# Retimed load slots for the weight tiles of heads groups 1 and 2 during the pipeline ramp

A Trainium2 kernel in raw Bass, reviewed for correctness before it was run.

## The reference

~~~python
import numpy as np
import jax
import jax.numpy as jnp
def _softmax(x, axis=-1):
    return jax.nn.softmax(x, axis=axis)
def _gelu(x):
    return jax.nn.gelu(x, approximate=True)
def _silu(x):
    return jax.nn.silu(x)
def _sigmoid(x):
    return jax.nn.sigmoid(x)
def _layernorm(x, axis=-1, eps=1e-05):
    m = jnp.mean(x, axis=axis, keepdims=True)
    v = jnp.var(x, axis=axis, keepdims=True)
    return (x - m) / jnp.sqrt(v + eps)
def _scatter_add(tgt, idx, src, axis=0):
    return tgt.at[idx].add(src)
def _segment_sum(src, seg, n):
    return jax.ops.segment_sum(src, seg, n)
kernel_name = 'mk_flamingo_gated_d1_seqx_r4_f1fa02'
def setup_inputs(seed: int=0):
    np.random.seed(seed)
    _w = jnp.asarray
    def _rec_inputs():
        import jax
        import jax.numpy as jnp
        _rk = jax.random.key(seed)
        x = -4.161e-06 + 1 * jax.random.normal(jax.random.fold_in(_rk, 1), (4, 512, 512), jnp.float32)
        _lenS = 512 - jax.random.randint(jax.random.fold_in(_rk, 7), (4,), 0, max(1, 512 // 4) + 1, jnp.int32)
        _lenS2 = 512 - jax.random.randint(jax.random.fold_in(_rk, 8), (4,), 0, max(1, 512 // 4) + 1, jnp.int32)
        _ctx_2048P = jax.random.normal(jax.random.fold_in(_rk, 11), (4, 16, 512), jnp.float32)
        _ctx_2048c = jax.random.dirichlet(jax.random.fold_in(_rk, 511), 0.3 * jnp.ones((16,), jnp.float32), (4, 512))
        _ctx_2048t = jnp.einsum('bsk,bkd->bsd', _ctx_2048c, _ctx_2048P)
        _ctx_2048t = _ctx_2048t * jax.lax.rsqrt(jnp.mean(jnp.square(_ctx_2048t)) + 1e-12) * 0.953939
        ctx_2048 = -0.000192764 + 0.999654 * (_ctx_2048t + 0.3 * jax.random.normal(jax.random.fold_in(_rk, 611), (4, 512, 512), jnp.float32))
        _g = jax.random.normal(jax.random.fold_in(_rk, 9001), (2, 1), jnp.float32)
        _g = jnp.sign(_g) * jnp.maximum(jnp.abs(_g), 1.0) + (_g == 0) * 1.0
        g_xattn = _g[0]
        g_ffn = _g[1]
        return (x, ctx_2048, g_xattn, g_ffn)
    x, ctx_2048, g_xattn, g_ffn = _rec_inputs()
    def _L0_xattn_setup():
        import jax, jax.numpy as jnp
        import numpy as np
        FP8_MAX = 448.0
        EPS = 1e-05
        def _fp8_roundtrip(x):
            return x.astype(jnp.float8_e4m3fn).astype(jnp.float32)
        def _div_clamp_fp8(x, scale):
            y = jnp.clip(x.astype(jnp.float32) / scale, -FP8_MAX, FP8_MAX)
            y = y.astype(jnp.bfloat16).astype(jnp.float32)
            return _fp8_roundtrip(y)
        def _ln(x, w, b):
            mu = jnp.mean(x, axis=-1, keepdims=True)
            var = jnp.mean(jnp.square(x - mu), axis=-1, keepdims=True)
            return (x - mu) * jax.lax.rsqrt(var + EPS) * w + b
        def _fp8_linear_pertensor(x, wq, w_scale, in_scale):
            xq = _div_clamp_fp8(x, in_scale)
            return jnp.einsum('bsi,oi->bso', xq * in_scale, wq) * w_scale
        def _gqa(q, k, v):
            scale = 1.0 / np.sqrt(q.shape[-1])
            scores = jnp.einsum('bsghd,btgd->bghst', q, k) * scale
            p = jax.nn.softmax(scores, axis=-1)
            return jnp.einsum('bghst,btgd->bsghd', p, v)
        key = jax.random.key(seed)
        ks = jax.random.split(key, 8)
        B, S, SC, H, NH, G, D = (2, 512, 128, 512, 16, 8, 128)
        def qw(k, out_f, in_f):
            w = jax.random.normal(k, (out_f, in_f), jnp.float32) * 0.02
            sc = jnp.max(jnp.abs(w)) / FP8_MAX
            return (_fp8_roundtrip(w / sc), sc.astype(jnp.float32))
        wq, wq_s = qw(ks[0], NH * D, H)
        wqx, wqx_s = qw(ks[1], NH * D, H)
        wk, wk_s = qw(ks[2], G * D, H)
        wv, wv_s = qw(ks[3], G * D, H)
        wproj, wp_s = qw(ks[4], H, 2 * NH * D)
        return {'hidden_states': jax.random.normal(ks[5], (B, S, H), jnp.float32), 'cond': jax.random.normal(ks[6], (B, SC, H), jnp.float32), 'ln_w': jnp.ones((H,), jnp.float32), 'ln_b': jnp.zeros((H,), jnp.float32), 'wq': wq, 'wq_scale': wq_s, 'q_in_scale': jnp.full((H,), 0.05, jnp.float32), 'wqx': wqx, 'wqx_scale': wqx_s, 'qx_in_scale': jnp.full((H,), 0.05, jnp.float32), 'wk': wk, 'wk_scale': wk_s, 'k_in_scale': jnp.full((H,), 0.05, jnp.float32), 'wv': wv, 'wv_scale': wv_s, 'v_in_scale': jnp.full((H,), 0.05, jnp.float32), 'w_kv_x': jax.random.normal(ks[7], (2 * G * D, H), jnp.float32) * 0.02, 'qln_w': jnp.ones((D,), jnp.float32), 'qln_b': jnp.zeros((D,), jnp.float32), 'kln_w': jnp.ones((D,), jnp.float32), 'kln_b': jnp.zeros((D,), jnp.float32), 'qxln_w': jnp.ones((D,), jnp.float32), 'qxln_b': jnp.zeros((D,), jnp.float32), 'kxln_w': jnp.ones((D,), jnp.float32), 'kxln_b': jnp.zeros((D,), jnp.float32), 'wproj': wproj, 'proj_w_scale': wp_s, 'proj_in_scale': jnp.asarray(0.05, jnp.float32), 'proj_smooth': jnp.full((2 * NH * D,), 0.05, jnp.float32)}
    _L0_xattn_all = _L0_xattn_setup()
    _L0_xattn_in = {k: v for k, v in _L0_xattn_all.items() if k in ('ln_w', 'ln_b', 'wq', 'wq_scale', 'q_in_scale', 'wqx', 'wqx_scale', 'qx_in_scale', 'wk', 'wk_scale', 'k_in_scale', 'wv', 'wv_scale', 'v_in_scale', 'w_kv_x', 'qln_w', 'qln_b', 'kln_w', 'kln_b', 'qxln_w', 'qxln_b', 'kxln_w', 'kxln_b', 'wproj', 'proj_w_scale', 'proj_in_scale', 'proj_smooth')}
    del _L0_xattn_all
    def _L0_ffn_setup():
        import jax, jax.numpy as jnp
        import numpy as np
        EPS = 1e-05
        def _quant_weight(w):
            scale = jnp.clip(jnp.mean(jnp.abs(w)), EPS, None)
            wq = jnp.clip(jnp.round(w / scale), -1.0, 1.0) * scale
            return w + jax.lax.stop_gradient(wq - w)
        def _quant_act(x):
            scale = 127.0 / jnp.clip(jnp.max(jnp.abs(x), axis=-1, keepdims=True), EPS, None)
            xq = jnp.clip(jnp.round(x * scale), -128.0, 127.0) / scale
            return x + jax.lax.stop_gradient(xq - x)
        def bitlinear(x, w):
            return jnp.einsum('btc,oc->bto', _quant_act(x), _quant_weight(w))
        key = jax.random.key(seed)
        k1, k2, k3 = jax.random.split(key, 3)
        B, T, C, F = (2, 1024, 512, 2048)
        x = jax.random.normal(k1, (B, T, C), dtype=jnp.float32)
        w_gate_up = jax.random.normal(k2, (2 * F, C), dtype=jnp.float32) * 0.02
        w_down = jax.random.normal(k3, (C, F), dtype=jnp.float32) * 0.02
        return {'x': x, 'w_gate_up': w_gate_up, 'w_down': w_down}
    _L0_ffn_all = _L0_ffn_setup()
    _L0_ffn_in = {k: v for k, v in _L0_ffn_all.items() if k in ('w_gate_up', 'w_down')}
    del _L0_ffn_all
    return {'x': x, 'ctx_2048': ctx_2048, 'g_xattn': g_xattn, 'g_ffn': g_ffn, 'L0_xattn_ln_w': _L0_xattn_in['ln_w'], 'L0_xattn_ln_b': _L0_xattn_in['ln_b'], 'L0_xattn_wq': _L0_xattn_in['wq'], 'L0_xattn_wq_scale': _L0_xattn_in['wq_scale'], 'L0_xattn_q_in_scale': _L0_xattn_in['q_in_scale'], 'L0_xattn_wqx': _L0_xattn_in['wqx'], 'L0_xattn_wqx_scale': _L0_xattn_in['wqx_scale'], 'L0_xattn_qx_in_scale': _L0_xattn_in['qx_in_scale'], 'L0_xattn_wk': _L0_xattn_in['wk'], 'L0_xattn_wk_scale': _L0_xattn_in['wk_scale'], 'L0_xattn_k_in_scale': _L0_xattn_in['k_in_scale'], 'L0_xattn_wv': _L0_xattn_in['wv'], 'L0_xattn_wv_scale': _L0_xattn_in['wv_scale'], 'L0_xattn_v_in_scale': _L0_xattn_in['v_in_scale'], 'L0_xattn_w_kv_x': _L0_xattn_in['w_kv_x'], 'L0_xattn_qln_w': _L0_xattn_in['qln_w'], 'L0_xattn_qln_b': _L0_xattn_in['qln_b'], 'L0_xattn_kln_w': _L0_xattn_in['kln_w'], 'L0_xattn_kln_b': _L0_xattn_in['kln_b'], 'L0_xattn_qxln_w': _L0_xattn_in['qxln_w'], 'L0_xattn_qxln_b': _L0_xattn_in['qxln_b'], 'L0_xattn_kxln_w': _L0_xattn_in['kxln_w'], 'L0_xattn_kxln_b': _L0_xattn_in['kxln_b'], 'L0_xattn_wproj': _L0_xattn_in['wproj'], 'L0_xattn_proj_w_scale': _L0_xattn_in['proj_w_scale'], 'L0_xattn_proj_in_scale': _L0_xattn_in['proj_in_scale'], 'L0_xattn_proj_smooth': _L0_xattn_in['proj_smooth'], 'L0_ffn_w_gate_up': _L0_ffn_in['w_gate_up'], 'L0_ffn_w_down': _L0_ffn_in['w_down']}
def reference(x, ctx_2048, g_xattn, g_ffn, L0_xattn_ln_w, L0_xattn_ln_b, L0_xattn_wq, L0_xattn_wq_scale, L0_xattn_q_in_scale, L0_xattn_wqx, L0_xattn_wqx_scale, L0_xattn_qx_in_scale, L0_xattn_wk, L0_xattn_wk_scale, L0_xattn_k_in_scale, L0_xattn_wv, L0_xattn_wv_scale, L0_xattn_v_in_scale, L0_xattn_w_kv_x, L0_xattn_qln_w, L0_xattn_qln_b, L0_xattn_kln_w, L0_xattn_kln_b, L0_xattn_qxln_w, L0_xattn_qxln_b, L0_xattn_kxln_w, L0_xattn_kxln_b, L0_xattn_wproj, L0_xattn_proj_w_scale, L0_xattn_proj_in_scale, L0_xattn_proj_smooth, L0_ffn_w_gate_up, L0_ffn_w_down):
    import jax
    import jax.numpy as jnp
    def _L0_xattn_ref(hidden_states, cond, ln_w, ln_b, wq, wq_scale, q_in_scale, wqx, wqx_scale, qx_in_scale, wk, wk_scale, k_in_scale, wv, wv_scale, v_in_scale, w_kv_x, qln_w, qln_b, kln_w, kln_b, qxln_w, qxln_b, kxln_w, kxln_b, wproj, proj_w_scale, proj_in_scale, proj_smooth):
        import jax, jax.numpy as jnp
        import numpy as np
        FP8_MAX = 448.0
        EPS = 1e-05
        def _fp8_roundtrip(x):
            return x.astype(jnp.float8_e4m3fn).astype(jnp.float32)
        def _div_clamp_fp8(x, scale):
            y = jnp.clip(x.astype(jnp.float32) / scale, -FP8_MAX, FP8_MAX)
            y = y.astype(jnp.bfloat16).astype(jnp.float32)
            return _fp8_roundtrip(y)
        def _ln(x, w, b):
            mu = jnp.mean(x, axis=-1, keepdims=True)
            var = jnp.mean(jnp.square(x - mu), axis=-1, keepdims=True)
            return (x - mu) * jax.lax.rsqrt(var + EPS) * w + b
        def _fp8_linear_pertensor(x, wq, w_scale, in_scale):
            xq = _div_clamp_fp8(x, in_scale)
            return jnp.einsum('bsi,oi->bso', xq * in_scale, wq) * w_scale
        def _gqa(q, k, v):
            scale = 1.0 / np.sqrt(q.shape[-1])
            scores = jnp.einsum('bsghd,btgd->bghst', q, k) * scale
            p = jax.nn.softmax(scores, axis=-1)
            return jnp.einsum('bghst,btgd->bsghd', p, v)
        b, s, _ = hidden_states.shape
        sc = cond.shape[1]
        d = qln_w.shape[0]
        nh = wq.shape[0] // d
        g = wk.shape[0] // d
        hpg = nh // g
        ln_out = _ln(hidden_states, ln_w, ln_b)
        q = _fp8_linear_pertensor(ln_out, wq, wq_scale, q_in_scale).reshape(b, s, g, hpg, d)
        q = _ln(q, qln_w, qln_b)
        k = _fp8_linear_pertensor(ln_out, wk, wk_scale, k_in_scale).reshape(b, s, g, d)
        k = _ln(k, kln_w, kln_b)
        v = _fp8_linear_pertensor(ln_out, wv, wv_scale, v_in_scale).reshape(b, s, g, d)
        core = _gqa(q, k, v).reshape(b, s, nh * d)
        qx = _fp8_linear_pertensor(ln_out, wqx, wqx_scale, qx_in_scale).reshape(b, s, g, hpg, d)
        qx = _ln(qx, qxln_w, qxln_b)
        kvx = jnp.einsum('bsi,oi->bso', cond, w_kv_x)
        kx, vx = jnp.split(kvx, 2, axis=-1)
        kx = _ln(kx.reshape(b, sc, g, d), kxln_w, kxln_b)
        vx = vx.reshape(b, sc, g, d)
        xout = _gqa(qx, kx, vx).reshape(b, s, nh * d)
        cat = jnp.concatenate([core, xout], axis=-1)
        catq = _div_clamp_fp8(cat, proj_smooth)
        return jnp.einsum('bsi,oi->bso', catq, wproj) * (proj_in_scale * proj_w_scale)
    def _L0_ffn_ref(x, w_gate_up, w_down):
        import jax, jax.numpy as jnp
        import numpy as np
        EPS = 1e-05
        def _quant_weight(w):
            scale = jnp.clip(jnp.mean(jnp.abs(w)), EPS, None)
            wq = jnp.clip(jnp.round(w / scale), -1.0, 1.0) * scale
            return w + jax.lax.stop_gradient(wq - w)
        def _quant_act(x):
            scale = 127.0 / jnp.clip(jnp.max(jnp.abs(x), axis=-1, keepdims=True), EPS, None)
            xq = jnp.clip(jnp.round(x * scale), -128.0, 127.0) / scale
            return x + jax.lax.stop_gradient(xq - x)
        def bitlinear(x, w):
            return jnp.einsum('btc,oc->bto', _quant_act(x), _quant_weight(w))
        h = bitlinear(x, w_gate_up)
        a, b = jnp.split(h, 2, axis=-1)
        h = jax.nn.silu(a) * b
        return bitlinear(h, w_down)
    x = x + jnp.tanh(g_xattn[0]) * _L0_xattn_ref(_layernorm(x, axis=-1), ctx_2048, L0_xattn_ln_w, L0_xattn_ln_b, L0_xattn_wq, L0_xattn_wq_scale, L0_xattn_q_in_scale, L0_xattn_wqx, L0_xattn_wqx_scale, L0_xattn_qx_in_scale, L0_xattn_wk, L0_xattn_wk_scale, L0_xattn_k_in_scale, L0_xattn_wv, L0_xattn_wv_scale, L0_xattn_v_in_scale, L0_xattn_w_kv_x, L0_xattn_qln_w, L0_xattn_qln_b, L0_xattn_kln_w, L0_xattn_kln_b, L0_xattn_qxln_w, L0_xattn_qxln_b, L0_xattn_kxln_w, L0_xattn_kxln_b, L0_xattn_wproj, L0_xattn_proj_w_scale, L0_xattn_proj_in_scale, L0_xattn_proj_smooth)
    x = x + jnp.tanh(g_ffn[0]) * _L0_ffn_ref(_layernorm(x, axis=-1), L0_ffn_w_gate_up, L0_ffn_w_down)
    return x
_drawn_inputs = setup_inputs
def setup_inputs(seed=0):
    import zlib
    import numpy as np
    out = dict(_drawn_inputs(seed))
    spreads = {'L0_xattn_ln_w': (1.0, 0.6),
     'L0_xattn_ln_b': (0.0, 0.1),
     'L0_xattn_q_in_scale': (0.05000000074505806, 0.6),
     'L0_xattn_qx_in_scale': (0.05000000074505806, 0.6),
     'L0_xattn_k_in_scale': (0.05000000074505806, 0.6),
     'L0_xattn_v_in_scale': (0.05000000074505806, 0.6),
     'L0_xattn_qln_w': (1.0, 0.6),
     'L0_xattn_qln_b': (0.0, 0.8),
     'L0_xattn_kln_w': (1.0, 0.6),
     'L0_xattn_kln_b': (0.0, 0.8),
     'L0_xattn_qxln_w': (1.0, 0.6),
     'L0_xattn_qxln_b': (0.0, 0.8),
     'L0_xattn_kxln_w': (1.0, 0.6),
     'L0_xattn_kxln_b': (0.0, 0.8),
     'L0_xattn_proj_smooth': (0.05000000074505806, 0.2)}
    factors = {}
    for name, (base, spread) in spreads.items():
        noise = np.random.default_rng([zlib.crc32(name.encode()), seed]).standard_normal(out[name].shape)
        drawn = base * np.exp(spread * noise) if base else spread * noise
        out[name] = jnp.asarray(drawn.astype(out[name].dtype))
    for name, factor in factors.items():
        out[name] = (out[name] * factor).astype(out[name].dtype)
    return out
~~~

## The kernel before

This version passed the check below.

Parts that the change does not touch are left out, as marked.

~~~python
from contextlib import ExitStack
import concourse.bass as bass
from concourse import mybir
ALU = mybir.AluOpType
ACT = mybir.ActivationFunctionType
AX = mybir.AxisListType.X
F32 = mybir.dt.float32
F16 = mybir.dt.float16
BF16 = mybir.dt.bfloat16
U16 = mybir.dt.uint16
RMAX = bass.bass_isa.ReduceOp.max
EPS = 1e-5
MAGIC = 12582912.0
NB, S, DM, D, NG = 4, 512, 512, 128, 8
NT = NB * 4
NIT = NB * NG
SLOTS = 16
NSLOT = NIT * SLOTS
NHC = NIT * 4
VSCALE = 2.0 ** -14
PSCALE = 2.0 ** 11
HEAD_VEC = [0, 0, 1, 1, 2, 3]
HEAD_ORDER = [0, 4, 1, 5, 2, 3]
RATIO_OF = [0, 0, 1, 1, 2, 3]
FIRST, PAST = -26, NSLOT + 20
PVLAG = 9
PVS = ((0,), (1, 2), (3,), ())
GEMM_AT = 9
TILES = ((0, 0), (0, 1), (1, 0), (1, 1), (2, 0), (2, 1), (3, 0), (3, 1))
HEADS_AT = (10, 12, 14, 16, 18, 22)
FACTORS_AT = 6
TILE_LOAD = (-8, -4, -3, -1, -13, -12)
RAMP_LOAD = (-27, -26, -25, -20, -20, -19)
W0_AT = -22
PREP = {"mean": 2, "near": 3, "far": 4, "hi": 5, "lo": 6}
KV_AT = {"spread": 3, "whole": 4, "fac": 5}
KV_PREP = {"part": 2, "mid": 6, "hi": 7, "lo": 8}
STORE_W = 10
POOL_HI = 2
ACT_NORM = 2 * 4
WG_AT, CAT_AT, X2_AT = (444, 490), (474, 498), 507
RAMP = -4
OUT_AT = {"clip": 17, "field": 18, "step": 19, "add": 20, "sub": (21, 23), "store": 26}
JOBS_FROM, TERN_FROM = 92, 309
SCALE_AT = {"sum": 303, "whole": 308, "fac": 309}
FLAG_AT = {"sum": 306, "whole": 324, "fac": 325}
X_AT = {
    "load": (1, 2, 3, 4),
    "stats": (6, 8, 9, 10),
    "rstd": (10,),
    "norm": (13, 14, 15, 16),
    "turn": (19, 24, 35, 51),
    "ctx": (62, 63, 64, 65),
    "quant": tuple(range(62, 102)),
    "bound": (70, 72, 74, 76),
    "cxp": (82,),
    "cxs": (83,),
    "cxw": (84,),
    "cxf": (85,),
    "mid": (90, 92, 94, 96),
    "parts": (104, 104, 104, 104),
}
EARLY = (0, 8, 16, 24, 31)
SPLIT = (23, 29)
COLS = [(0, 256, 0), (256, 512, 1), (512, 640, 2), (640, 768, 3)]
def tiles_at(n, step=0):
    it, j = divmod(n - GEMM_AT + 2 * SLOTS, SLOTS)
    return [(it, *TILES[j // 2])] if j % 2 == step and 0 <= it < NIT else []
def heads_at(n):
    out = []
    for o in range(6):
        it, j = divmod(n - HEADS_AT[o] + SLOTS, SLOTS)
        if j == 0 and 0 <= it < NIT:
            out.append((it, o))
    return out
def place_of(it, t):
    return it * 6 + (t if it < 2 else (t + 2) % 6)
def load_slot(it, t):
    return RAMP_LOAD[t] if it == 1 else (it - 2) * SLOTS + TILE_LOAD[t]
def tiles_of(n, after):
    return [(it, t) for it in range(1, NG) for t in (4, 5, 0, 1, 2, 3) if load_slot(it, t) == n - after]
def prep_at(n, what):
    return [(it, t) for it, t in tiles_of(n, PREP[what]) if t < 4]
def kv_prep_at(n, what):
    return [(it, t) for it, t in tiles_of(n, KV_PREP[what]) if t >= 4]
def kv_at(n, what):
    return [it for it in range(1, NG) if n == load_slot(it, 4) + KV_AT[what]]
def x_steps(n, what):
    b, at = divmod(n, NG * SLOTS)
    if not 0 <= b < NB - 1:
        return []
    return [(b + 1, t) for t, when in enumerate(X_AT[what]) if when == at]
def out_at(n):
    hc, t = divmod(n - PVLAG, 4)
    return [hc] if 0 <= hc < NHC and t == 2 else []
def pairs_at(n, when):
    pair, j = divmod(n - when, 8)
    return [pair] if j == 0 and 0 <= pair < NHC // 2 else []
def stored(pairs, i):
    return 16 * ((pairs - i + 2) // 3)
SUMS = [("sum", "wgu", j, j) for j in range(32)] + [("sum", "wd", j, 32 + j) for j in range(16)]
SPLITS = [("split", "wp", j, j) for j in range(32)]
JOBS = [t for i in range(16) for t in SUMS[3 * i:3 * i + 3] + SPLITS[2 * i:2 * i + 2]]
JOBS += [("scale", None, 0, 0)]
JOBS += [("tern", "wgu", j, j) for j in range(32)] + [("tern", "wd", j, 32 + j) for j in range(16)]
K0 = 6 * NG
LAST_SPLIT = max(m for m, job in enumerate(JOBS) if job[0] == "split")
LAST_SUM = max(m for m, job in enumerate(JOBS) if job[0] == "sum")
def job_slots():
    scale = JOBS.index(("scale", None, 0, 0))
    at = {JOBS_FROM + m * 8 // 3: m for m in range(scale)}
    at.update({TERN_FROM + (m - scale) * 8 // 3: m for m in range(scale, len(JOBS))})
    at[JOBS_FROM - 4] = -1
    return at
JOB_AT = job_slots()
def job_tables():
    value, before = {}, {}
    count = {}
    store, summed = {}, {}
    def up(name, m):
        count[name] = count.get(name, 0) + (16 if name.startswith(("l_st", "raw")) else 1)
        value[name, m] = count[name]
    for k in range(K0):
        up(f"raw_ld{k % 3}", k)
    for m, (what, _, _, _) in enumerate(JOBS):
        i = (K0 + m) % 2
        before[m] = (store.get(i), summed.get(i))
        if what != "scale":
            up(f"raw_ld{i}", K0 + m)
        if what == "sum":
            up("l_sum", m)
        elif what == "tern":
            up("l_t1", m)
            up("l_t2", m)
            up(f"l_st{i}", m)
            store[i] = m
        elif what == "split":
            for name in ("l_hi", "l_lo", f"l_st{i}", "l_ab"):
                up(name, m)
            store[i] = summed[i] = m
    return value, before
JV, JB = job_tables()
def wait_b_n(q, tiles):
    q.wait_ge("b_n", min(tiles, ACT_NORM))
    q.wait_ge("b_na", tiles - ACT_NORM)
def ring_tables():
    order = []
    for n in range(FIRST, PAST):
        now = [("AB"[half], it * 4 + tt) for it, tt, half in tiles_at(n)]
        now += [("T", it * 6 + o) for it, o in heads_at(n)]
        now += [("X", 4 * b + kt) for b, kt in x_steps(n, "turn")]
        now += [("W", it) for it in kv_at(n, "whole")] + [("C", b) for b, _ in x_steps(n, "cxw")]
        now += [("S", 0)] * (n == SCALE_AT["whole"]) + [("F", 0)] * (n == FLAG_AT["whole"])
        order += [(n, use) for use in now]
    bank, older = {}, {}
    last = {k: ("X0", 0) for k in range(4)}
    long, short = [5, 6, 0, 1, 2, 3], [7]
    for n, use in order:
        if n >= RAMP:
            long = [k for k in long if k >= 5]
        turn = long if use[0] in "AB" else short
        k = turn.pop(0)
        turn.append(k)
        bank[use] = k
        if k in last:
            older[use] = last[k]
        last[k] = use
    return bank, older, [last[k] for k in range(4)]
BANK, OLDER, RAMP_LAST = ring_tables()
def xy_value(b, kt, v):
    return v * 4 + kt + 1 if b == 0 else 16 * b + 4 * kt + v + 1
def xq_value(b, v):
    return v + 1 if b == 0 else 4 + 8 * (b - 1) + 2 * v + 2
class Queue:
    def __init__(self, engine, name, sems):
        self.e, self.name, self.sems = engine, name, sems
        self.passed, self.links = {}, 0
    def wait_ge(self, sem, value):
        if value > self.passed.get(sem, 0):
            self.passed[sem] = value
            self.e.wait_ge(self.sems[sem], value)
    def done(self, instruction):
        self.links += 1
        instruction.then_inc(self.sems[self.name], 1)
        self.e.wait_ge(self.sems[self.name], self.links)
SEMS = (
    "const x_ld ctx_ld w_ld0 w_ld1 raw_ld0 raw_ld1 raw_ld2 w_st0 w_st1 cat_st0 cat_st1 cat_st2 l_st0 l_st1 "
    "wg_ld wd_ld wpl_ld cat_ld0 cat_ld1 x2_ld0 x2_ld1 o_st0 o_st1 "
    "pre_v pre_p pre_a pre_h pre_r pre_f pre_w const_ready x_mv x_rs x_n x_tr xy x_w x_q "
    "cx_pt cxp cxs cxw cxf cx_md cx_hi cx_lo wxp wxs wxw wxf wx_pt wm wc w_hi w_dn gf "
    "ga gb vh vx_lo a_st b_st a_rs b_rs a_n b_n b_na hd_tr y32 hd_hi hd_lo "
    "scores mx exp rc sc hi lo tr0 tr1 tr2 tr3 pv o_y o_c o_w o_q "
    "l_sum l_r l_ar l_sc l_t1 l_t2 l_hi l_lo l_ab l_fr l_fa flag "
    "id_b pj x1 f_mv f_rs h1b h1_tr h1t gu sl hh hx h2m hq m3 h2_tr hqt dn fin "
    "pe_own dve_own act_own pool_own sp_own"
).split()
def flamingo(nc, x, ctx, w4, wkv, lnp, insc, hln, smooth, scal, wp, wgu, wd, ident, out):
    ws = nc.dram_tensor("ws", (NG, 128, 8192), F16, kind="Internal").ap()
    catd = nc.dram_tensor("catd", (NB, 128, 32, S), F16, kind="Internal").ap()
    wpld = nc.dram_tensor("wpld", (128, 32, 512), F16, kind="Internal").ap()
    wgt = nc.dram_tensor("wgt", (128, 32, 512), BF16, kind="Internal").ap()
    wdt = nc.dram_tensor("wdt", (128, 16, 512), BF16, kind="Internal").ap()
    with ExitStack() as top:
        psum = top.enter_context(nc.psum_tensor("psum", [128, 8, 512], F32))
        def sbt(stack, name, shape, dt):
            return stack.enter_context(nc.sbuf_tensor(name, shape, dt))
        c = lambda name, shape, dt=F32: sbt(top, name, shape, dt)
        idf = c("idf", [128, 128])
        ones, spread = c("ones", [128, 128]), c("spread", [128, 128])
        lnp_s, hln_s = c("lnp_s", [128, 8]), c("hln_s", [128, 4, 2])
        smo_s, scal_s = c("smo_s", [128, 32]), c("scal_s", [128, 8])
        ratio = c("ratio", [128, 4, 6])
        ysc, ybi = c("ysc", [128, 4, 4]), c("ybi", [128, 4, 4])
        eps6, mhalf = [c(f"eps6_{i}", [128, 6]) for i in range(4)], c("mhalf", [128, 8])
        hw, hb = c("hw", [128, 4]), c("hb", [128, 4])
        aco = c("aco", [128, 32])
        tg, cproj = c("tg", [128, 2]), c("cproj", [128, 1])
        wsum = c("wsum", [128, 48])
        wsc = c("wsc", [128, 8])
        wmean, magic = c("wmean", [128, 3, 5]), c("magic", [128, 1])
        wbt = c("wbt", [128, 2, 8192], F16)
        xqt = c("xqt", [128, 2, 4, 2048], BF16)
        wps = c("wps", [128, 32, 512], F16)
        cmx, wmx = c("cmx", [128, 4, 2]), c("wmx", [128, 8, 4])
        cfa, wfa = c("cfa", [128, 4]), c("wfa", [128, 8])
        kfac = [c(f"kfac{i}", [128, 4]) for i in range(4)]
        cpt = c("cpt", [128, 4])
        lsum, flag = c("lsum", [128, 35]), c("flag", [128, 1], mybir.dt.int32)
        raw = [c(f"raw{i}", [128, 768]) for i in range(3)]
        phase_a = ExitStack()
        a = lambda name, shape, dt=F32: sbt(phase_a, name, shape, dt)
        wb = [wbt[:, i, 0:6144].rearrange("p (h k n) -> p h k n", h=2, k=4) for i in range(2)]
        wkvb = [wbt[:, i, 6144:8192].rearrange("p (h k n) -> p h k n", h=2, k=4) for i in range(2)]
        xq = [xqt[:, i] for i in range(2)]
        ctxh = a("ctxh", [128, 2, 4, 512], F16)
        xt = a("xt", [128, 4, 512])
        xst, xmv, xr = a("xst", [128, 4, 6]), a("xmv", [128, 4, 2]), a("xr", [128, 4, 4])
        xh = [a(f"xh{i}", [128, 4, 6, 128]) for i in range(2)]
        ast, bst = [a(f"ast{i}", [128, 2, 6]) for i in range(2)], [a(f"bst{i}", [128, 6]) for i in range(2)]
        ars, brs = [a(f"ars{i}", [128, 2, 4]) for i in range(2)], [a(f"brs{i}", [128, 2, 2]) for i in range(2)]
        y32 = [a(f"y32_{i}", [128, 512]) for i in range(2)]
        qk = [a(f"qk{i}", [128, 6, 2, 512], F16) for i in range(2)]
        first = qk[1][:, 0, 0, :].bitcast(F32)
        cm, rcm, cv, cv2, hf, hm2, root, hr2 = (first[:, 8 * i:8 * i + 4] for i in range(8))
        ha, hm = first[:, 64:72], first[:, 72:80]
        insc_s = first[:, 96:112].rearrange("p (a b) -> p a b", a=4)
        rins = first[:, 80:96].rearrange("p (a b) -> p a b", a=4)
        vv = [a(f"vv{i}", [128, 4, 2, 2, 128], F16) for i in range(3)]
        pp = [a(f"pp{i}", [128, 2, 512], F16) for i in range(4)]
        pt = [a(f"pt{i}", [128, 2, 4, 512], F16) for i in range(2)]
        nmx = a("nmx", [128, 8])
        psm, prs = a("psm", [128, 8]), a("prs", [128, 8])
        cc, xtmp = a("cc", [128, 1024], BF16), a("xtmp", [128, 1024], BF16)
        cy = [a(f"cy{i}", [128, 1024], BF16) for i in range(3)]
        phase_a.close()
        phase_b = ExitStack()
        bb = lambda name, shape, dt=F32: sbt(phase_b, name, shape, dt)
        x1 = [bb(f"x1_{i}", [128, 512]) for i in range(3)]
        h1 = bb("h1", [128, 512])
        h1b = bb("h1b", [128, 512], BF16)
        idb = bb("idb", [128, 128], BF16)
        h1t = [bb(f"h1t{i}", [128, 4, 128], BF16) for i in range(2)]
        fst, fmv, frs = bb("fst", [128, 6]), bb("fmv", [128, 2]), bb("frs", [128, 8])
        am, am2 = [bb(f"am{i}", [128, 4]) for i in range(3)], [bb(f"am2_{i}", [128, 8]) for i in range(3)]
        sl = [bb(f"sl{i}", [128, 512]) for i in range(2)]
        fo = [bb(f"fo{i}", [128, 512]) for i in range(2)]
        wpl = bb("wpl", [128, 32, 512], F16)
        wds = bb("wds", [128, 16, 512], BF16)
        hh = bb("hh", [128, 2048])
        hq = bb("hq", [128, 2048], BF16)
        hqt = [bb(f"hqt{i}", [128, 16, 128], BF16) for i in range(2)]
        phase_b.close()
        wgs = xqt[:].rearrange("p a b c -> p (a b c)").rearrange("p (k n) -> p k n", k=4)
        cat = [wbt[:, i, :].rearrange("p (k n) -> p k n", k=32) for i in range(2)]
        xr2 = [raw[i][:, 0:512] for i in range(2)]
        late_src = {"wgu": wgu, "wd": wd, "wp": wp}
        SB = lambda n: psum[:, n % 4, :]
        OB = psum[:, 4, :]
        PJ = lambda T: psum[:, 2 if T == 1 else 0, :]
        TR = psum[:, 1, :].bitcast(BF16)
        DN = psum[:, 2, :]
        AB = [(psum[:, 3, :], psum[:, 4, :]), (psum[:, 5, :], psum[:, 6, :])]
        TR2 = psum[:, 7, :].bitcast(BF16)
        WBANK = lambda it: psum[:, BANK["W", it] if it else 4, 0:128]
        CBANK = lambda b: psum[:, BANK["C", b] if b else 4, 128:256]
        XBANK = lambda b, kt: psum[:, BANK["X", 4 * b + kt], :] if b > 0 else psum[:, kt, :]
        def out_place(hc):
            it, s = divmod(hc, 4)
            b, g = divmod(it, NG)
            return it, s, b, s // 2 * 16 + g * 2 + s % 2
        def pt_part(n):
            return pt[n // 4 % 2][:].rearrange("p u t s -> p (u t) s")[:, :, n % 4 * 128:(n % 4 + 1) * 128]
        s = {name: top.enter_context(nc.semaphore("s_" + name)) for name in SEMS}
        def attention_over(q):
# ... lines 295 to 308 left out
        def sp_program(handle):
# ... lines 310 to 336 left out
            def load_job(m):
                what, src, j, _ = JOBS[m]
                if what == "scale":
                    return
                k = K0 + m
                if m < 2:
# ... lines 343 to 394 left out
            for n in range(FIRST, PAST):
                if 0 <= n - 3 < NSLOT:
                    turn(n - 3)
                nw, j = divmod(n + 7 + 2 * SLOTS, SLOTS)
                if j < 8 and NG <= nw < NIT:
                    load_w(nw, j)
# ... lines 401 to 407 left out
                for k in range(8):
                    it, at = divmod(n - STORE_W - k + 2 * SLOTS, SLOTS)
                    if at == 0 and 0 <= it < NG:
                        store_w(it, k)
# ... lines 412 to 446 left out
        def pe_program(handle):
# ... lines 448 to 546 left out
            def scores(n):
                it, sl_ = divmod(n, SLOTS)
                att, h, st = sl_ // 8, sl_ // 4 % 2, sl_ % 4
                i, jq, jk = it % 2, att * 2 + h, 4 + att
# ... lines 551 to 571 left out
            def project(T, k0, k1):
# ... lines 573 to 584 left out
                if k1 < 32:
                    return
                with e.If(flag_value[0] != 0):
                    e.wait_ge(s["wpl_ld"], 16)
# ... lines 589 to 685 left out
        def dve_program(handle):
# ... lines 687 to 707 left out
            def head_sums(it, t):
# ... lines 709 to 713 left out
                q.wait_ge("wc", k - 2)
                return e.tensor_reduce(wmean[:, k % 3, 0:h], src, AX, ALU.add)
            def head_means(it, t):
                k = place_of(it, t)
# ... lines 718 to 744 left out
            def to_e4m3(src, tmp, dst):
# ... lines 746 to 748 left out
                q.done(e.tensor_tensor(src, src, tmp, ALU.add))
                return e.tensor_tensor(dst, src, tmp, ALU.subtract)
            def x_quant(b, k):
                part, step = divmod(k, 5)
# ... lines 753 to 834 left out
            def job(m):
                if JOBS[m][0] != "tern":
                    return
                i = (K0 + m) % 2
                f, ob = raw[i][:, 0:512], raw[i][:, 512:768].bitcast(BF16)[:, 0:512]
# ... lines 840 to 1264 left out
        def pool_program(handle):
# ... lines 1266 to 1346 left out
            def head_hi(it, o):
                j, n = HEAD_ORDER[o], it * 6 + o
                q.wait_ge("y32", n + 1)
                q.wait_ge("scores", (it - 1) * SLOTS)
                e.tensor_scalar(qk[it % 2][:, j, 0, :], y32[n % 2][:], 1.0, 1.0, ALU.mult,
                                ALU.mult).then_inc(s["hd_hi"], 1)
# ... lines 1353 to 1394 left out
            for n in range(FIRST, PAST):
                ph, j = divmod(n, SLOTS)
                for it, tt, half in tiles_at(n - 1):
                    if half == 0:
# ... lines 1399 to 1443 left out
def layout(i):
    import numpy as np
    get = lambda k: np.asarray(i[k])
    L = lambda k: get("L0_xattn_" + k)
# ... lines 1448 to 1472 left out
    }
    return {k: np.ascontiguousarray(v) for k, v in out.items()}
def kernel(**inputs):
    import concourse.bacc as _bacc
# ... lines 1477 to 1479 left out
    args = [nc.dram_tensor(k, v.shape, mybir.dt.from_np(v.dtype), kind="ExternalInput").ap()
            for k, v in arrays.items()]
    out = nc.dram_tensor("out_0", (NB * S, DM), F32, kind="ExternalOutput").ap()
    flamingo(nc, *args, out)
    r = _run(nc, [arrays], core_ids=[0])
    return r.results[0]["out_0"].reshape(NB, S, DM)
~~~

## The change

The change spreads weight preparation over the ramp so that less of it lands in the crowded slots before the first scores. The last three tiles of group 1 load later, at -16, -13 and -12. Group 2 gets its own table, `NEXT_LOAD`, which places its six loads between -6 and 1 instead of between -13 and -1. The preparation stages follow automatically, because they are derived from `load_slot`, and groups from 3 on keep the steady `TILE_LOAD` timing.

~~~diff
--- before.py
+++ after.py
@@ -29,9 +29,10 @@
 TILES = ((0, 0), (0, 1), (1, 0), (1, 1), (2, 0), (2, 1), (3, 0), (3, 1))
 HEADS_AT = (10, 12, 14, 16, 18, 22)
 FACTORS_AT = 6
 TILE_LOAD = (-8, -4, -3, -1, -13, -12)
-RAMP_LOAD = (-27, -26, -25, -20, -20, -19)
+RAMP_LOAD = (-27, -26, -25, -16, -13, -12)
+NEXT_LOAD = (-3, -1, 0, 1, -6, -5)
 W0_AT = -22
 PREP = {"mean": 2, "near": 3, "far": 4, "hi": 5, "lo": 6}
 KV_AT = {"spread": 3, "whole": 4, "fac": 5}
 KV_PREP = {"part": 2, "mid": 6, "hi": 7, "lo": 8}
@@ -75,9 +76,9 @@
     return out
 def place_of(it, t):
     return it * 6 + (t if it < 2 else (t + 2) % 6)
 def load_slot(it, t):
-    return RAMP_LOAD[t] if it == 1 else (it - 2) * SLOTS + TILE_LOAD[t]
+    return (RAMP_LOAD, NEXT_LOAD)[it - 1][t] if it <= 2 else (it - 2) * SLOTS + TILE_LOAD[t]
 def tiles_of(n, after):
     return [(it, t) for it in range(1, NG) for t in (4, 5, 0, 1, 2, 3) if load_slot(it, t) == n - after]
 def prep_at(n, what):
     return [(it, t) for it, t in tiles_of(n, PREP[what]) if t < 4]
~~~

## The check

The check is the build for the chip, then a run in the instruction-level simulator with its race detector on. The run must end, and the outputs must be finite and agree with the reference within bounds. The ways it can end:

A. it passes
B. a data race: two accesses to the same memory (SBUF, PSUM or DRAM) that nothing orders, a PSUM bank conflict among them
C. a semaphore race: a wait that different increments can meet, or an increment or clear that is not ordered with a wait and can change what the wait sees
D. deadlock or hang: instructions wait on each other for ever, whether the build finds the cycle, the simulator stops, or the run times out
E. NaN or inf turns up in an output or on the way
F. wrong values: finite, but they differ from the reference by more than the check allows
G. a read of memory that was never written or still holds another tile's data, or an access out of bounds
H. the build refuses the kernel: no space, an operand or instruction that the hardware rules do not allow, or a check of the builder such as low-precision accumulation
I. the chip stops the program with an error

## The review, before the run

The slots set each engine's program order. `load_slot` moves a tile's load and every stage hung on it: `PREP` at +2 to +6, `KV_PREP` at +2 to +8, and `KV_AT` at +3 to +5.

**Order of places: safe.** Group 1 loads in place order 6..11 at -27, -26, -25, -16, -13, -12. Group 2 loads as t4, t5, t0, t1, t2, t3 at -6, -5, -3, -1, 0, 1, which matches `(t + 2) % 6`. Group 3 starts at slot 3. The `raw_ld{k%3}` counts keep their order.

**Deadline of group 2: safe by slot count.** Its first GEMM is at slot 9. Tile 3 loads at 1 and its `lo` runs at 7. `store_w(2, k)` starts at 10.

**`wb` reuse: safe.** Group 2 writes `wbt[:, 0]` from slot 1 on, and the GEMMs of group 0 run from -23 to -8.

**The `raw` ring of three: least trusted.** Place k uses `raw[k % 3]`. No other fp32 buffer of 768 columns is declared, so centring must be in place and `lo` must be the last reader of `raw`. The old steady gaps agree: place 15 to 18 is 7 slots (`lo` at +6), and place 18 to 21 is 9 slots (`lo` at +8). Each reload comes at least one slot after the release. The old ramp reloaded no earlier than the slot of the release.

With `NEXT_LOAD`:
- Place 12 (t4) loads at -6 and its `lo` is at 2. Place 15 (t1) takes the same buffer at -1, and its mean is at 1.
- Place 13 loads at -5 and its `lo` is at 3. Place 16 loads at 0, and its mean is at 2.
- Place 14 loads at -3 and its `lo` is at 3. Place 17 loads at 1, and its mean is at 3.
- Places 15 and 18 meet in slot 5, and places 16 and 19 meet in slot 6.

The mean of place 15 is `head_sums`, a `tensor_reduce` over the tile in `dve_program` at slot 1. It needs load 15, which needs `lo` of place 12 at slot 2.

If `lo` is on the Vector engine, that engine waits for its own later instruction.

If `lo` is on Pool, Pool's slot 2 begins with `for it, tt, half in tiles_at(n - 1)`. `tiles_at(1)` is (group 1, tile 2, half 0), so this step probably waits for that tile's statistics. Pool cannot read PSUM (the Trainium skill, "PSUM — Partial Sum Buffer"), so another engine makes them. If the Vector engine does so in slot 2, it is already stuck in slot 1. The cycle closes there too. It stays open only if the statistics are issued before the mean in slot 1.

**Group 1, kv tiles: second doubt.** Tile 5 loads at -12, so its `lo` is at -4. The first B tile of group 1 is at `tiles_at(-5)` and appears to need the kv weights. PE then waits for that `lo`, which is harmless only if slot -4 reaches `lo` before anything that wants that B tile. The old `lo` was at -11.

**Bank 7: third doubt.** `W` of group 2 moves from -9 to -2, the slot of head transpose (0, 2). Both use bank 7. Previously W was at an odd slot from group 2 on and T always at an even one, and W(2) preceded every T. `OLDER` records the previous use of bank 7 too, but the waits that apply it are not shown. A wait written for the old order could give a PSUM race or a cycle.

**Counter order.** `mid` of place 13 and `far` of place 14 both fall in slot 1. The two `hi` stages share slot 2, and the two `lo` stages share slot 3. If the wb loop ran before the kv loop, `wc`, `w_hi` or `w_dn` would count out of place order. The old distance was 4 slots; it is now 2.

**Numerics, shapes and space: safe.** No operand, dtype or allocation changes, so only order can break.

Chances: A 0.20, B 0.10, C 0.02, D 0.62, E 0.01, F 0.02, G 0.01, H 0.01, I 0.01.

Forecast: D

## The result

The version deadlocked.

~~~text
DeadlockException: Deadlock detected!
simulate(): machine quiescent with 32 timeline(s) still parked — deadlock:
  core 0 I-16942: parked on SemWait { wait: SyncWait { sync_type: semaphore, id: 158, ant_name: Some("s_gb"), wait_mode: sem_ge_imm, wait_value: Some(5), wait_reg: None }, receive_overhead_ns: 7 }
  core 0 I-16944: parked on DeviceAcquire { device: Engine { engine: DVE, component: WAIT_STAGE }, role: OTHER, parts: DeviceParts { mask: 65535, mode: 0 } }
  core 0 I-23853: parked on SemWait { wait: SyncWait { sync_type: semaphore, id: 162, ant_name: Some("s_b_st"), wait_mode: sem_ge_imm, wait_value: Some(5), wait_reg: None }, receive_overhead_ns: 8 }
  core 0 I-23855: parked on DeviceAcquire { device: Engine { engine: Activation, component: WAIT_STAGE }, role: OTHER, parts: DeviceParts { mask: 65535, mode: 0 } }
  core 0 I-23857: parked on DeviceAcquire { device: Engine { engine: Activation, component: WAIT_STAGE }, role: OTHER, parts: DeviceParts { mask: 65535, mode: 0 } }
  core 0 I-3022: parked on DeviceAcquire { device: Engine { engine: PE, component: WAIT_STAGE }, role: OTHER, parts: DeviceParts { mask: 65535, mode: 0 } }
  core 0 I-3022: parked on SemWait { wait: SyncWait { sync_type: semaphore, id: 155, ant_name: Some("s_w_dn"), wait_mode: sem_ge_imm, wait_value: Some(12), wait_reg: None }, receive_overhead_ns: 29 }
  core 0 I-3023: parked on DeviceAcquire { device: Engine { engine: PE, component: WAIT_STAGE }, role: OTHER, parts: DeviceParts { mask: 65535, mode: 0 } }
  core 0 I-3024: parked on DeviceAcquire { device: Engine { engine: PE, component: WAIT_STAGE }, role: OTHER, parts: DeviceParts { mask: 65535, mode: 0 } }
  core 0 I-3025: parked on DeviceAcquire { device: Engine { engine: PE, component: WAIT_STAGE }, role: OTHER, parts: DeviceParts { mask: 65535, mode: 0 } }
  core 0 I-3026: parked on DeviceAcquire { device: Engine { engine: PE, component: WAIT_STAGE }, role: OTHER, parts: DeviceParts { mask: 65535, mode: 0 } }
  core 0 I-3027: parked on DeviceAcquire { device: Engine { engine: PE, component: WAIT_STAGE }, role: OTHER, parts: DeviceParts { mask: 65535, mode: 0 } }
  core 0 I-3028: parked on DeviceAcquire { device: Engine { engine: PE, component: WAIT_STAGE }, role: OTHER, parts: DeviceParts { mask: 65535, mode: 0 } }
  core 0 I-3029: parked on DeviceAcquire { device: Engine { engine: PE, component: WAIT_STAGE }, role: OTHER, parts: DeviceParts { mask: 65535, mode: 0 } }
  core 0 I-3033: parked on DeviceAcquire { device: Engine { engine: PE, component: WAIT
~~~

## The repair

A later version passed the same check. Against the failing version:

~~~diff
--- before.py
+++ after.py
@@ -24,20 +24,20 @@
 RATIO_OF = [0, 0, 1, 1, 2, 3]
 FIRST, PAST = -26, NSLOT + 20
 PVLAG = 9
 PVS = ((0,), (1, 2), (3,), ())
 GEMM_AT = 9
 TILES = ((0, 0), (0, 1), (1, 0), (1, 1), (2, 0), (2, 1), (3, 0), (3, 1))
 HEADS_AT = (10, 12, 14, 16, 18, 22)
 FACTORS_AT = 6
 TILE_LOAD = (-8, -4, -3, -1, -13, -12)
-RAMP_LOAD = (-27, -26, -25, -16, -13, -12)
-NEXT_LOAD = (-3, -1, 0, 1, -6, -5)
+RAMP_LOAD = (-27, -26, -25, -16, -14, -13)
+FIRST_LOADS = {1: RAMP_LOAD, 2: (-4, 0, 1, 2, -8, -7), 3: (9, 12, 13, 15, 5, 6)}
 W0_AT = -22
 PREP = {"mean": 2, "near": 3, "far": 4, "hi": 5, "lo": 6}
 KV_AT = {"spread": 3, "whole": 4, "fac": 5}
 KV_PREP = {"part": 2, "mid": 6, "hi": 7, "lo": 8}
 STORE_W = 10
 POOL_HI = 2
 ACT_NORM = 2 * 4
 WG_AT, CAT_AT, X2_AT = (444, 490), (474, 498), 507
 RAMP = -4
@@ -71,19 +71,19 @@
     out = []
     for o in range(6):
         it, j = divmod(n - HEADS_AT[o] + SLOTS, SLOTS)
         if j == 0 and 0 <= it < NIT:
             out.append((it, o))
     return out
 def place_of(it, t):
     return it * 6 + (t if it < 2 else (t + 2) % 6)
 def load_slot(it, t):
-    return (RAMP_LOAD, NEXT_LOAD)[it - 1][t] if it <= 2 else (it - 2) * SLOTS + TILE_LOAD[t]
+    return FIRST_LOADS[it][t] if it in FIRST_LOADS else (it - 2) * SLOTS + TILE_LOAD[t]
 def tiles_of(n, after):
     return [(it, t) for it in range(1, NG) for t in (4, 5, 0, 1, 2, 3) if load_slot(it, t) == n - after]
 def prep_at(n, what):
     return [(it, t) for it, t in tiles_of(n, PREP[what]) if t < 4]
 def kv_prep_at(n, what):
     return [(it, t) for it, t in tiles_of(n, KV_PREP[what]) if t >= 4]
 def kv_at(n, what):
     return [it for it in range(1, NG) if n == load_slot(it, 4) + KV_AT[what]]
 def x_steps(n, what):
~~~

## Why

**Where each engine stopped.** PE is parked on `s_w_dn` >= 12, the DVE on `s_gb` >= 5 and Activation on `s_b_st` >= 5.

**Which product these are.** `TILES` gives each group four B halves, so the fifth B product is group 1, tt 0. `tiles_at` places it at n = -5: -5 - 9 + 32 = 18, and `divmod(18, 16)` is (1, 2), which is `TILES[1]` = (0, 1). The matching A half is at -7.

If `s_w_dn` counts finished weight tiles, as its values suggest, 12 means six tiles of group 0 and six of group 1. `place_of(1, 5)` is 11, so the twelfth is kv tile 5 of group 1. A B product of group 1 therefore waits for that tile.

**When that tile is ready.** Its last stage is `lo`, eight slots after its load (`KV_PREP`).
- Before the change: load at -19, `lo` at -11.
- After the change, with `RAMP_LOAD = (-27, -26, -25, -16, -13, -12)`: load at -12, `lo` at -4.

So `tiles_at` starts the product in slot -5, and the tables issue the tile's last stage in slot -4.

**Code order and the cycle.** A PE wait on a later slot is harmless by itself, because another engine can run ahead. Here the other engines also need the product:
- PE cannot finish the fifth B product without the twelfth `w_dn`.
- The DVE waits for that product (`gb` 5), and Activation waits for `b_st` 5, by its name the statistics made from it.
- The twelfth `w_dn` is due in slot -4. It most likely lies behind one of those two waits, on one of those engines or on one that needs them.

If the statistics follow the product by one slot, as in Pool's printed `tiles_at(n - 1)`, they too fall in slot -4. The `lo` would then stand behind them there.

**What the repair does.** `RAMP_LOAD` becomes `(-27, -26, -25, -16, -14, -13)`. The `lo` of tile 5 moves to -5, the slot of the product and one before -4. The twelfth `w_dn` then no longer stands behind a wait for `gb` 5 or `b_st` 5. This orders the program correctly; it does not silence the simulator. The entry -16 for tile 3 was kept, and its `lo` at -10 precedes the A product at -7.

**The other lines of the repair.** The entries for groups 2 and 3 do not touch the twelfth `w_dn`. They fit the ring `raw[k % 3]`. In the failing version place 15 has its mean in slot 1, while place 12, in the same buffer, has its `lo` in slot 2. Place 16 has 2 against 3, and places 17, 18 and 19 meet their predecessors in the same slot. In the repaired version the first read comes after the predecessor's `lo` for all of these: 2 against 0, 3 against 1, 4 against 2, 7 against 6, 8 against 7. Place 20 has 11 against 8. Rewriting `load_slot` as a dictionary lookup only carries the tables.

**Not settled.** PE stopped in the ramp, at the product of slot -5 and before slots 1 and 2, so nothing shows whether the ring would have hung next. The engine that runs the kv `lo`, the slot of the DVE wait and the exact lines of the waits are left out, and the list of parked timelines is cut off. A smaller candidate for the observed cycle is moving just the two kv entries of group 1 one slot earlier. That change alone was not run, and the ring may need the rest.

## On a chip

The same cycle of semaphore waits would hang a chip, because PE waits for an increment that stands behind waits for PE's own product. This rests on the tool's list of parked waits, and on the Trainium skill, "Debugging Trainium Hangs", which names an unsatisfiable set of semaphore waits as a cause of kernel hangs.

## The review in hindsight

The letter was right, but the mechanism it ranked first was not the one that stopped the run. "The `raw` ring of three: least trusted" concerns slots 1 and 2, which PE, parked at the product of slot -5, never reached. Whether that cycle is real stays open, although the repair's tables do remove the overlap it computed.

The observed hang is the "second doubt". It found `lo` at -4 and the B tile at -5, and then stopped at "harmless only if slot -4 reaches `lo` before anything that wants that B tile". That condition was left as it stood. The review applied the printed `tiles_at(n - 1)` to slot 2 but not to slot -4, where it returns the same B tile. If B halves are consumed there too (the printed branch is `if half == 0:` and the rest is left out), that puts a consumer and the `lo` in one slot, which would have strengthened this doubt.

The remark "Each reload comes at least one slot after the release" describes the old steady timing and is no requirement. In the repaired version places 13, 18 and 19 load one slot before their predecessor's `lo`. What the review then compared, first read against `lo`, is the better test.

## What to carry to other kernels

When the start of a pipelined stage is moved in a table, add the offset of its last step and compare the result with the slot of the first consumer, for every row of the table and in the ramp as well as the steady state. If the last step lands in the consumer's slot or a later one, list which engines wait for that consumer's result before they reach the last step. If the last step stands behind any of those waits, the program hangs. Check a buffer ring separately: see that each reload waits for the predecessor's last use, and compare each first read with that last use, because the first hang can hide later ones.
